# A change to a kernel

A Trainium2 kernel in raw Bass. Each change is traced through the code before it is run; then its result is given, and at the end why.

## The inputs

From the reference program:

~~~python
kernel_name = 'mk_seq_preln_d2_jaxref_r8_393f93'
~~~

The reference program's inputs, by name, type and shape:

~~~text
L0_attn_x: float32 [16, 512, 128]
L0_attn_w_dw: float32 [128, 3]
L0_attn_w_pw: float32 [128, 128]
L0_attn_w_qkv: float32 [384, 128]
L0_attn_w_o: float32 [128, 128]
L0_attn_w_gate: float32 [128, 128]
L0_attn_b_gate: float32 [128]
L0_attn_ln_g: float32 [128]
L0_attn_ln_b: float32 [128]
L0_attn_w_moe_gate: float32 [4, 128]
L0_attn_w1: float32 [4, 512, 128]
L0_attn_b1: float32 [4, 512]
L0_attn_w2: float32 [4, 128, 512]
L0_attn_b2: float32 [4, 128]
L0_ffn_gate_w: float32 [8, 128]
L0_ffn_expert_w1: float32 [8, 128, 256]
L0_ffn_expert_w2: float32 [8, 256, 128]
L0_ffn_ln_gamma: float32 [128]
L0_ffn_ln_beta: float32 [128]
L1_attn_Wq: float32 [128, 128]
L1_attn_Wk: float32 [128, 128]
L1_attn_Wv: float32 [128, 128]
L1_ffn_wr: float32 [128, 8]
L1_ffn_br: float32 [8]
L1_ffn_w1: float32 [8, 128, 512]
L1_ffn_b1: float32 [8, 512]
L1_ffn_w2: float32 [8, 512, 128]
L1_ffn_b2: float32 [8, 128]
~~~

## The kernel

This version passes the check below. Parts that the changes do not touch are left out, as marked.

~~~python
from contextlib import ExitStack
from dataclasses import dataclass
import numpy as np
import concourse.bass as bass
from concourse import mybir
F32 = mybir.dt.float32
F32R = mybir.dt.float32r
BF16 = mybir.dt.bfloat16
I32 = mybir.dt.int32
U32 = mybir.dt.uint32
ALU = mybir.AluOpType
ACT = mybir.ActivationFunctionType
AX = mybir.AxisListType
P = 128
BATCHES = 16
SEQ = 512
CT = SEQ // P
TOKENS = BATCHES * SEQ
TILES = TOKENS // P
# ... lines 20 to 23 left out
LN_EPS = 1e-5
ROW = (132, 260)
# ... lines 26 to 30 left out
DEPTH = 8
# ... lines 32 to 36 left out
class SimpleWhere:
    index: object
    row: object
    jump: object
    passed: object
    limit: object
    back: object
# ... lines 44 to 51 left out
        WCOLS[name] = (at, at + n)
        at += n
    return at
NW = _columns()
CCOLS = {}
def _const_columns():
    at = 0
    for name, n in [("ident", P), ("cos", SEQ), ("sin", SEQ), ("tri", P), ("block", P),
                    ("heads", HEADS), ("before", P), ("ids", TILES), ("iota", EXPERTS),
                    ("region", EXPERTS), ("slots", NSLOT)]:
        CCOLS[name] = (at, at + n)
        at += n
    return at
NCONST = _const_columns()
def program(nc, x, xt, wsmall, consts, w1t, w2t, wr0, wr1, out):
    rows_dram = [nc.dram_tensor(f"rows{i}", (ROWS, ROW[i]), F32, kind="Internal").ap() for i in range(2)]
    gates_dram = nc.dram_tensor("gates", (MOE, TILES, P), F32, kind="Internal").ap()
    z_dram = nc.dram_tensor("z_rows", (2, SEQ), F32, kind="Internal").ap()
    den_dram = nc.dram_tensor("den_rows", (HEADS, CT, P), F32, kind="Internal").ap()
    mid_dram = nc.dram_tensor("mid", (NSLOT * SLOT, P), F32, kind="Internal").ap()
    with ExitStack() as ctx:
        def sb(name, shape, dt=F32):
            return ctx.enter_context(nc.sbuf_tensor(name, shape, dt))
        X = sb("X", [P, TILES, P])
        W = sb("W", [P, NW])
        C = sb("C", [P, NCONST])
        before = sb("before", [P, P], BF16)
        ones = sb("ones", [P, P], BF16)
        minus_half = sb("minus_half", [P, CT])
        eps = sb("eps", [P, CT])
# ... lines 82 to 88 stand in the diff
        def w(name):
            a, b = WCOLS[name]
            return W[:, a:b]
        def c(name):
            a, b = CCOLS[name]
            return C[:, a:b]
        scattered = [[ctx.enter_context(nc.semaphore(f"scattered{layer}_{u}")) for u in range(RINGS[layer])] for layer in range(2)]
        stored = [[ctx.enter_context(nc.semaphore(f"stored{layer}_{u}")) for u in range(DEPTH)] for layer in range(2)]
        shared = dict(nc=nc, X=X, w=w, c=c, PS=PS, before=before, ones=ones,
                      minus_half=minus_half, eps=eps, scratch=scratch)
        slots = dict(slot_row=slot_row, slot_expert=slot_expert, where=where)
        with ExitStack() as front, ExitStack() as sems:
            H = front.enter_context(nc.sbuf_tensor("H", [P, TOKENS], F32))
            LG = front.enter_context(nc.sbuf_tensor("LG", [P, TILES * MOE], F32))
            raw1 = front.enter_context(nc.sbuf_tensor("raw1", [P, MOE * 512], F32))
            w1_in = [sems.enter_context(nc.semaphore(f"w1_in{q}")) for q in range(MOE)]
            attention_front(sems=sems, wsmall=wsmall, consts=consts, W=W, C=C, x=x, xt=xt, z_dram=z_dram, den_dram=den_dram, H=H, LG=LG, raw1=raw1, w1_in=w1_in, w1t=w1t, **shared)
            mixture(sems=sems, H=H, LG=LG, raw1=raw1, w1_in=w1_in, gates_dram=gates_dram, w2t=w2t, rows=rows_dram[0], scattered=scattered[0], **slots, **shared)
        clear_semaphores(nc)
        with ExitStack() as sems:
            routed(0, sems=sems, rows=rows_dram[0], weights=wr0, dest=mid_dram, stored=stored[0], **slots, **shared)
            softmax_attention(sems=sems, mid=mid_dram, rows=rows_dram[1], scattered=scattered[1], **slots, **shared)
            routed(1, sems=sems, rows=rows_dram[1], weights=wr1, dest=out, stored=stored[1], **slots, **shared)
def clear_semaphores(nc):
    nc.all_engine_barrier(sem_only=True)
    used = sorted(nc.released_uncleared_semaphores)
    nc.gpsimd.sem_clear(range(used[0], used[-1] + 1))
    nc.all_engine_barrier(sem_only=True)
def after_previous(eng, sem, b, per=1):
    if not (isinstance(b, int) and b == 0):
        eng.wait_ge(sem, b * per)
# ... lines 120 to 122 left out
def attention_front(nc, sems, X, w, c, PS, before, ones, minus_half, eps, scratch, H, LG, raw1, w1_in, w1t, wsmall, consts, W, C, x, xt, z_dram, den_dram):
    with ExitStack() as ctx:
        def sb(name, shape, dt=F32):
            return ctx.enter_context(nc.sbuf_tensor(name, shape, dt))
        def sem(name):
            return sems.enter_context(nc.semaphore("a_" + name))
# ... lines 129 to 196 left out
        def diagonal(t, u, tile):
            base = t[:, u, tile, 0, 0:1]
            ap = [list(base.ap[0]), [P + HD, 4], [4 * HD, 4], [1, HD]]
            return bass.AP(tensor=base.tensor, offset=base.offset, ap=ap)
        XT = X[:, :, :].rearrange("p t d -> p (t d)")
        def columns(t, b):
            return t[:, bass.ds(b * SEQ, SEQ)]
        def final(c_):
            return isinstance(c_, int) and c_ == BATCHES - 1
        def tokens(b, t):
            return H[:, bass.ds(b * SEQ + t * P, P)]
# ... lines 208 to 224 left out
        def _(sp):
            def load(b):
                after_previous(sp, x_in, b, 16)
                src = x[bass.ds(b, 1), :, :].rearrange("o (c p) d -> p (o c) d", p=P)
                sp.dma_start(columns(H, b).rearrange("p (c d) -> p c d", c=CT), src).then_inc(x_in, 16)
                sp.dma_start(columns(XT, b), xt[:, bass.ds(b * SEQ, SEQ)]).then_inc(xt_in, 16)
# ... lines 231 to 259 left out
        def _(pool):
# ... lines 261 to 266 left out
            def inverse_deviation(b, stats_ready, mean_var, sums, done, result, ready, offset, offset_ready, used, below, per=1):
# ... lines 268 to 270 left out
                nc.gpsimd.tensor_tensor(sums[:, :], mean_var[:, :, 1], eps[:, 0:CT], ALU.add).then_inc(done, 1)
                pool.wait_ge(done, b + 1)
                nc.gpsimd.tensor_tensor(result, sums[:, :], minus_half[:, :], ALU.pow).then_inc(ready, 1)
# ... lines 274 to 279 left out
            def shift_z(b):
                pool.wait_ge(scaled, b + 1)
                nc.gpsimd.tensor_tensor(x2c[:, :], x2c[:, :], sb2[:, 1, :], ALU.add).then_inc(z_ready, 1)
            def mask_last(b, t):
                pool.wait_ge(raw_ready, 4 * b + t + 1)
                last = am[:, 3, :].rearrange("p (g q) -> p g q", g=4)
                nc.gpsimd.tensor_tensor(last, last, c("tri").unsqueeze(1).to_broadcast([P, 4, P]),
                                        ALU.mult).then_inc(last_ready, 1)
            def keep_x1(b, u):
                after_previous(pool, x2_step, b, 2)
                after_previous(pool, carried, b)
                nc.gpsimd.tensor_tensor(carrier[:, :], minus_half[:, :], minus_half[:, :], ALU.mult).then_inc(carried, 1)
# ... lines 292 to 298 left out
            def sum_rotated(f, n):
                pool.wait_ge(qk_read, 2 * f + n + 1)
                nc.gpsimd.tensor_tensor(rot[:, n, 0, :], rot[:, n, 0, :], rot[:, n, 1, :], ALU.add).then_inc(rot_summed, 1)
# ... lines 302 to 333 left out
        def _(pe):
# ... lines 335 to 367 left out
            def scores(b, u, t, f):
# ... lines 369 to 379 left out
                for g in range(4):
                    for j in range(4):
                        rows, cols = slice(32 * j, 32 * j + HD), slice(t * P, (t + 1) * P)
# ... lines 383 to 503 left out
        def _(act):
# ... lines 505 to 535 left out
            def spread_scale2_in(b):
                act.wait_ge(scale2_out, 16 * b + 16)
                after_previous(act, z_ready, b)
                act.dma_start(sb2[:, :, :], z_dram.unsqueeze(0).to_broadcast([P, 2, SEQ])).then_inc(sb2_in, 16)
# ... lines 540 to 578 left out
            def spread_den_in(b):
                act.wait_ge(den_out, 16 * b + 16)
                after_previous(act, wo_psum, b)
                src = den_dram.rearrange("h t p -> h (t p)").unsqueeze(1).to_broadcast([HEADS, HD, SEQ])
# ... lines 583 to 600 left out
            def copy_logits(b, c_):
                act.wait_ge(lg_psum, b + 1)
                bank = 0 if final(c_) and not final(b) else 7
                nc.scalar.activation(LG[:, bass.ds(b * (CT * MOE), CT * MOE)], PS[:, bank, 0:CT * MOE],
# ... lines 605 to 652 left out
        def _(dve):
            nc.vector.memset(ones[:, :], 1.0)
            nc.vector.memset(minus_half[:, :], -0.5)
            nc.vector.memset(scratch[:, 1:2], 0.0)
            nc.vector.memset(eps[:, :], LN_EPS).then_inc(made, 1)
# ... lines 658 to 666 left out
            def rotate(b, n):
# ... lines 668 to 670 left out
                for o in range(2):
                    at, to = slice(64 * o, 64 * o + 64), slice(64 - 64 * o, 128 - 64 * o)
                    ins = nc.vector.tensor_tensor(rot[to, n, 1, :], PS[at, 1 - n, :], c("sin")[at], ALU.mult)
                ins.then_inc(qk_read, 1)
            def phi(b, u, n, dst):
                dve.wait_ge(exp_ready, 2 * b + n + 1)
                after_previous(dve, (q_stacked, k_stacked)[n], b, COPIES)
                nc.vector.scalar_tensor_tensor(dst[:, u, :], ex[:, n, :], 1.0, rot[:, n, 1, :], ALU.min,
                                               ALU.add).then_inc(phi_ready, 1)
            def prefix(b, u):
                dve.wait_ge(phi_ready, 2 * b + 2)
                after_previous(dve, prod_ready, b)
                nc.vector.tensor_tensor_scan(kp[:, :], kphi[:, u, :], kphi[:, u, :], 0.0,
                                             ALU.add, ALU.max).then_inc(kp_ready, 1)
# ... lines 685 to 687 left out
            def invert(b):
                dve.wait_ge(den_psum, b + 1)
                nc.vector.tensor_scalar(den[:, 0, :], PS[:, 6, P:P + CT * HEADS], 1e-6, None, ALU.add).then_inc(den_step, 1)
# ... lines 691 to 693 left out
            def mask_scores(b, t):
                for j in range(3):
# ... lines 696 to 700 left out
                    nc.vector.tensor_tensor(am[:, j, :].rearrange("p (g q) -> p g q", g=4),
                                            PS[:, 1 + j, :].rearrange("p (g q) -> p g q", g=4),
                                            c("tri").unsqueeze(1).to_broadcast([P, 4, P]), ALU.mult).then_inc(am_ready, 1)
# ... lines 704 to 707 left out
            def close(b):
# ... lines 709 to 711 left out
                nc.vector.scalar_tensor_tensor(x2T[:, :], th[:, :], 1.0, PS[:, 7, :], ALU.add, ALU.mult).then_inc(x2_step, 1)
                dve.wait_ge(x2_step, 2 * b + 1)
                dve.wait_ge(x1_copied, b + 1)
                nc.vector.tensor_tensor(x2T[:, :], x2T[:, :], x1c[:, :], ALU.add).then_inc(x2_step, 1)
# ... lines 716 to 724 left out
            def residual2(b):
                dve.wait_ge(x2_step, 2 * b + 2)
                dve.wait_ge(xt_in, 16 * b + 16)
                nc.vector.tensor_tensor(columns(XT, b), columns(XT, b), x2T[:, :], ALU.add).then_inc(x_added, 1)
            def make_taps():
                dve.wait_ge(consts_in, 16)
                nc.vector.tensor_copy(before[:, :], c("before"))
# ... lines 732 to 735 left out
                nc.vector.scalar_tensor_tensor(taps[:, 2, :], w("pw"), w("dw")[:, 2:3], ident, ALU.mult,
                                               ALU.add).then_inc(taps_made, 1)
# ... lines 738 to 791 left out
def mixture(nc, sems, X, w, c, PS, before, ones, minus_half, eps, scratch, H, LG, raw1, w1_in, gates_dram, w2t, rows, slot_row, slot_expert, where, scattered):
    with ExitStack() as ctx:
        def sb(name, shape, dt=F32):
            return ctx.enter_context(nc.sbuf_tensor("m_" + name, shape, dt))
        def sem(name):
            return sems.enter_context(nc.semaphore("m_" + name))
# ... lines 798 to 802 left out
        gate = sb("gate", [P, MOE, TILES])
        carrier = sb("carrier", [P, CT])
        top = sb("top", [P, TILES])
        total = sb("total", [P, TILES])
# ... lines 807 to 815 left out
        parts = sem("parts")
# ... lines 817 to 825 left out
        routing = Routing(0, ctx, nc, sems, X, w, c, PS, before, ones, minus_half, eps, scratch, rows, slot_row, slot_expert, where,
# ... lines 827 to 867 left out
        def _(sp):
# ... lines 869 to 873 left out
            def one(b, v, p, r, tp, tr):
                if b is not None:
# ... lines 876 to 879 left out
                    src = gates_dram[:, bass.ds(b * CT, CT), :].rearrange("e t p -> e (t p)").unsqueeze(0)
                    sp.dma_start(gb[v][:, :, :], src.to_broadcast([P, MOE, SEQ])).then_inc(gb_in[v], 16)
            over_batches(sp, one)
            routing.sp_padding(sp)
        @block.gpsimd
        def _(pool):
            routing.pool_begin(pool)
            def sums(b, e, v):
                acc = oe[:, total_of(v), :]
                if e == 1:
                    pool.wait_ge(oe_ready, MOE * b + 1)
                    nc.gpsimd.tensor_tensor(carrier[:, :], minus_half[:, :], minus_half[:, :], ALU.mult).then_inc(carried, 1)
                    nc.gpsimd.tensor_tensor(acc, acc, XT[:, bass.ds(b * SEQ, SEQ)], ALU.add).then_inc(with_x, 1)
# ... lines 893 to 896 left out
                nc.gpsimd.tensor_tensor(acc, acc, oe[:, e, :], ALU.add).then_inc(summed, 1)
            def one(b, v, p, r, tp, tr):
# ... lines 899 to 901 left out
                route(routing.pool_inverse_deviation, pool, p, 1 - v, tp)
                if b is not None:
                    sums(b, 1, v)
                route(routing.pool_scatter, pool, r, v, tr)
            over_batches(pool, one)
            routing.pool_end(pool)
        @block.tensor
        def _(pe):
            first = lambda b: isinstance(b, int) and b == 0
            def up(b, v, n):
                if n == 0:
                    pe.wait_ge(parts, 2 * b + 2)
# ... lines 914 to 920 left out
                f = slice(n * P, (n + 1) * P)
# ... lines 922 to 924 left out
            def down(b, n):
# ... lines 926 to 929 left out
                f = slice(n * P, (n + 1) * P)
# ... lines 931 to 941 left out
            def back(b, v):
# ... lines 943 to 947 left out
                routing.pe_scores_columns(pe, b, oe[:, total_of(v), :])
# ... lines 949 to 954 left out
            def one(b, v, p, r, tp, tr):
                for n in range(N):
# ... lines 957 to 965 left out
                    if n == 8:
                        route(routing.pe_count, pe, r, v, tr)
            over_batches(pe, one)
        @block.scalar
        def _(act):
            def high(raw, hi, arrived, q):
                act.wait_ge(arrived[q], 16)
                cols = slice(q * SEQ, (q + 1) * SEQ)
# ... lines 974 to 979 left out
            def copy_back(p):
                act.wait_ge(back_psum, p + 1)
                nc.scalar.activation(X[:, bass.ds(p * CT, CT), :], PS[:, 7, :].rearrange("p (c d) -> p c d", c=CT),
# ... lines 983 to 995 left out
            def one(b, v, p, r, tp, tr):
                for n in range(N):
                    if n == 8 and p is not None:
                        copy_back(p)
                    if n == 7:
                        route(routing.act_exp, act, r, v, tr)
# ... lines 1002 to 1013 left out
            routing.pad(act, range(EXPERTS // 2, EXPERTS))
        @block.vector
        def _(dve):
            def split_first(b, v):
                rows = H[:, bass.ds(b * SEQ, SEQ)]
                nc.vector.tensor_copy(HH[:, v, :], rows).then_inc(parts, 1)
            def split_second(b, v):
                rows = H[:, bass.ds(b * SEQ, SEQ)]
                dve.wait_ge(parts, 2 * b + 1)
                nc.vector.tensor_tensor(HL[:, v, :], rows, HH[:, v, :].bitcast(F32), ALU.subtract).then_inc(parts, 1)
            def low(raw, hi, lo, q, done):
                dve.wait_ge(w_high, done + 1)
                cols = slice(q * SEQ, (q + 1) * SEQ)
# ... lines 1027 to 1029 left out
            wide = lambda a: a.unsqueeze(1).to_broadcast([P, MOE, TILES])
# ... lines 1031 to 1037 left out
            nc.vector.tensor_reduce(total[:, :], gate[:, :, :].rearrange("p e t -> p t e"), AX.X, ALU.add).then_inc(gate_step, 1)
# ... lines 1039 to 1043 left out
            routing.dve_begin(dve)
            def gated(b, e, v):
# ... lines 1046 to 1052 left out
                nc.vector.scalar_tensor_tensor(oe[:, e if e else total_of(v), :], PS[:, 3 + e % 2, :], w("b2")[:, e:e + 1],
                                               gb[v][:, e, :], ALU.add, ALU.mult).then_inc(oe_ready, 1)
            def one(b, v, p, r, tp, tr):
                for n in range(N):
# ... lines 1057 to 1077 left out
                    if n == 3:
                        route(routing.dve_largest, dve, r, v, tr)
                    if n == 4 and more:
                        split_first(b + 1, 1 - v)
                    if n == 5:
                        route(routing.dve_pick, dve, r, v, tr)
                    if n == 6 and more:
                        split_second(b + 1, 1 - v)
                    if n == 9:
                        route(routing.dve_statistics, dve, p, 1 - v, tp)
                    if n == 10:
                        route(routing.dve_place, dve, r, v, tr)
                    if n == 12:
                        route(routing.dve_gate, dve, r, v, tr)
                    if n == 13:
                        route(routing.dve_normalise, dve, p, 1 - v, tp)
            over_batches(dve, one)
            routing.dve_end(dve)
class Routing:
    def __init__(self, layer, ctx, nc, sems, X, w, c, PS, before, ones, minus_half, eps, scratch, rows, slot_row, slot_expert, where,
                 bank, scattered, x_ready):
        self.layer, self.nc, self.X, self.c, self.before, self.ones = layer, nc, X, c, before, ones
        self.minus_half, self.eps, self.scratch, self.rows = minus_half, eps, scratch, rows
        self.slot_row, self.slot_expert, self.where, self.x_ready = slot_row, slot_expert, where, x_ready
# ... lines 1102 to 1106 left out
        def sb(name, shape, dt=F32):
            return ctx.enter_context(nc.sbuf_tensor(f"r{layer}_" + name, shape, dt))
        def sem(name):
            return sems.enter_context(nc.semaphore(f"r{layer}_" + name))
# ... lines 1111 to 1114 left out
        self.row = sb("row", [P, buffers, CT, width])
# ... lines 1116 to 1128 left out
        self.posi = sb("posi", [P, buffers, CT], I32)
# ... lines 1130 to 1140 left out
        self.padi = sb("padi", [P, EXPERTS], I32)
        self.cleared = sem("cleared")
        self.ln = sem("ln")
        self.ln_stats = sem("ln_stats")
        self.ve_done = sem("ve_done")
        self.rstd_ready = sem("rstd_ready")
# ... lines 1147 to 1164 left out
        self.told_done = sem("told_done")
# ... lines 1166 to 1168 left out
    def dve_begin(self, dve):
        nc = self.nc
        nc.vector.tensor_copy(self.base[:, :], self.c("region")).then_inc(self.place_step, 1)
        if not self.layer:
            nc.vector.memset(self.where.index[:, :], 0)
        nc.vector.memset(self.row[:, :, :, P:ROW[self.layer]], 0.0).then_inc(self.place_step, 1)
        dve.wait_ge(self.place_step, 2)
    def dve_statistics(self, dve, b, u, turn):
        nc = self.nc
        wait_apart(dve, nc, self.x_ready, b + 1, self.scratch)
        for t in range(CT):
            xt = self.X[:, bass.ds(b * CT + t, 1), :].rearrange("p o d -> p (o d)")
# ... lines 1181 to 1184 left out
        ins.then_inc(self.ln_stats, 1)
    def dve_normalise(self, dve, b, u, turn):
        nc = self.nc
        dve.wait_ge(self.rstd_ready, b + 1)
        if not isinstance(turn, int) or turn:
            dve.wait_ge(self.scattered[u], 16 * CT * turn)
        for t in range(CT):
            xt = self.X[:, bass.ds(b * CT + t, 1), :].rearrange("p o d -> p (o d)")
            ins = nc.vector.tensor_scalar(self.row[:, u, t, 0:P], xt, self.mv[:, t, 0:1], self.rstd[:, t:t + 1],
                                          ALU.subtract, ALU.mult)
        ins.then_inc(self.xn_ready, 1)
    def dve_shift(self, dve, b, u, turn):
        dve.wait_ge(self.rstd_ready, b + (1 + self.rstd_lag))
# ... lines 1198 to 1200 left out
    def dve_largest(self, dve, b, u, turn):
# ... lines 1202 to 1206 left out
        if self.layer:
            nc.vector.tensor_tensor(self.lg[:, :, :], scores, self.bias.unsqueeze(1).to_broadcast(wide),
                                    ALU.add).then_inc(self.lg_ready, 1)
        else:
            dve.wait_ge(self.rstd_ready, b + 1)
            nc.vector.tensor_tensor(self.lg[:, :, :], scores, self.rstd[:, :].unsqueeze(2).to_broadcast(wide),
# ... lines 1213 to 1217 left out
        if not self.layer:
            wait_apart(dve, nc, self.pick, picks * b + 1, self.scratch)
            nc.vector.scalar_tensor_tensor(self.soft[:, 0, :, :], self.lg[:, :, :], 1.0, self.top[:, :, 0:1].to_broadcast(wide),
                                           ALU.subtract, ALU.subtract).then_inc(self.soft_ready, 1)
    def dve_pick(self, dve, b, u, turn):
# ... lines 1223 to 1235 left out
        for hot in (self.hot32, self.hot):
            ins = nc.vector.tensor_tensor(hot[:, :, :], self.c("iota").unsqueeze(1).to_broadcast(wide),
                                          self.first[:, :].unsqueeze(2).to_broadcast(wide), ALU.is_equal)
        ins.then_inc(self.hot_ready, 1)
    def dve_gate(self, dve, b, u, turn):
# ... lines 1241 to 1248 left out
        nc.vector.tensor_reduce(small[:, 0, :], self.soft[:, 0, :, :], AX.X, ALU.add).then_inc(self.gate_step, 1)
        dve.wait_ge(self.gate_step, 4 * b + 3)
        nc.vector.tensor_scalar(small[:, 1, :], small[:, 0, :], -1e-8 * float(np.e), 1.0, ALU.mult, ALU.add).then_inc(self.gate_step, 1)
        dve.wait_ge(self.gate_step, 4 * b + 4)
        nc.vector.reciprocal(self.row[:, u, :, COL_TV:COL_TV + 1], small[:, 1, :].unsqueeze(2)).then_inc(self.tv_ready, 1)
    def dve_place(self, dve, b, u, turn):
# ... lines 1255 to 1258 left out
        nc.vector.tensor_tensor(place[:, 0, :, :], counts, base[:, :].unsqueeze(1).to_broadcast([P, CT, EXPERTS]),
                                ALU.add).then_inc(self.place_step, 1)
        dve.wait_ge(self.place_step, 4 * b + 3)
        nc.vector.tensor_tensor(place[:, 1, :, :], place[:, 0, :, :], self.hot32[:, :, :], ALU.mult).then_inc(self.place_step, 1)
        nc.vector.tensor_tensor(base[:, :], base[:, :], totals, ALU.add).then_inc(self.place_step, 1)
        dve.wait_ge(self.place_step, 4 * b + 4)
        nc.vector.tensor_reduce(self.pos[:, :], place[:, 1, :, :], AX.X, ALU.add).then_inc(self.place_step, 1)
        dve.wait_ge(self.place_step, 4 * b + 6)
        if not self.layer:
            nc.vector.tensor_copy(self.where.row[:, bass.ds(b * CT, CT)], self.pos[:, :])
        nc.vector.tensor_copy(self.posi[:, u, :], self.pos[:, :]).then_inc(self.pos_ready, 1)
    def dve_end(self, dve):
# ... lines 1271 to 1276 left out
        nc.vector.tensor_tensor(self.over[:, :, :], self.got[:, :].unsqueeze(2).to_broadcast(by_expert),
                                self.slot_at[:, :].unsqueeze(1).to_broadcast(by_expert), ALU.is_gt).then_inc(table, 1)
        dve.wait_ge(table, 3)
        nc.vector.tensor_reduce(self.tiles[:, :], self.over[:, :, :], AX.X, ALU.add).then_inc(table, 1)
        dve.wait_ge(table, 4)
        nc.vector.tensor_tensor_scan(self.ends[:, :], self.tiles[:, :], self.tiles[:, :], 0.0, ALU.add, ALU.max).then_inc(table, 1)
        if not self.layer:
            nc.vector.tensor_scalar(self.where.jump[:, :], self.tiles[:, :], -float(SLOT), float(REGION), ALU.mult, ALU.add)
        nc.vector.tensor_scalar(self.jump[:, :], self.tiles[:, :], -float(SLOT), float(REGION), ALU.mult, ALU.add).then_inc(table, 1)
        dve.wait_ge(table, 6)
        by_slot = [P, NSLOT, EXPERTS]
        nc.vector.tensor_tensor(self.passed[:, :, :], self.c("slots").unsqueeze(2).to_broadcast(by_slot),
                                self.ends[:, :].unsqueeze(1).to_broadcast(by_slot), ALU.is_ge).then_inc(table, 1)
        dve.wait_ge(table, 7)
        nc.vector.tensor_reduce(self.number[:, :], self.passed[:, :, :], AX.X, ALU.add).then_inc(table, 1)
        dve.wait_ge(table, 8)
        nc.vector.tensor_scalar(self.slot_expert[:, :], self.number[:, :], float(EXPERTS - 1), None, ALU.min).then_inc(table, 1)
        nc.vector.tensor_tensor(self.passed[:, :, :], self.passed[:, :, :], self.jump[:, :].unsqueeze(1).to_broadcast(by_slot),
                                ALU.mult).then_inc(table, 1)
        dve.wait_ge(table, 10)
        nc.vector.tensor_reduce(self.skipped[:, :], self.passed[:, :, :], AX.X, ALU.add).then_inc(table, 1)
        dve.wait_ge(table, 11)
        nc.vector.tensor_tensor(self.slot_row[:, :], self.skipped[:, :], self.slot_at[:, :], ALU.add).then_inc(table, 1)
        dve.wait_ge(table, 12)
    def pool_begin(self, pool):
        nc = self.nc
        nc.gpsimd.memset(self.padding[:, :, :], 0.0).then_inc(self.ve_done, 1)
        pool.wait_ge(self.ve_done, 1)
# ... lines 1305 to 1309 left out
    def pool_inverse_deviation(self, pool, b, u, turn):
        nc = self.nc
        pool.wait_ge(self.ln_stats, b + 1)
        nc.gpsimd.tensor_tensor(self.ve[:, :], self.mv[:, :, 1], self.eps[:, 0:CT], ALU.add).then_inc(self.ve_done, 1)
        pool.wait_ge(self.ve_done, b + 2)
        if self.layer:
            after_previous(pool, self.xn_ready, b)
        nc.gpsimd.tensor_tensor(self.rstd[:, :], self.ve[:, :], self.minus_half[:, :], ALU.pow).then_inc(self.rstd_ready, 1)
    def pool_scatter(self, pool, b, u, turn):
# ... lines 1319 to 1324 left out
        after_previous(pool, self.told_done, b)
        nc.gpsimd.tensor_tensor(self.told[:, :], self.minus_half[:, :], self.minus_half[:, :], ALU.mult).then_inc(self.told_done, 1)
        for t in range(CT):
            nc.gpsimd.indirect_dma_start(
                out=self.rows, out_offset=bass.IndirectOffsetOnAxis(ap=self.posi[:, u, t:t + 1], axis=0),
                in_=self.row[:, u, t, :], in_offset=None).then_inc(self.scattered[u], 16)
    def pool_end(self, pool):
        for u in range(self.buffers):
            pool.wait_ge(self.scattered[u], 16 * TILES // self.buffers)
        pool.wait_ge(self.told_done, BATCHES)
    def act_normalise(self, act, b, u, turn):
# ... lines 1336 to 1339 left out
        nc.scalar.activation(self.row[:, u, :, COL_ID:COL_ID + 1], self.c("ids")[:, bass.ds(b * CT, CT)].unsqueeze(2), ACT.Copy)
        for t in range(CT):
            xt = self.X[:, bass.ds(b * CT + t, 1), :].rearrange("p o d -> p (o d)")
            ins = nc.scalar.activation(self.row[:, u, t, 0:P], xt, ACT.Identity, bias=self.shift[:, t:t + 1],
                                       scale=self.rstd[:, t:t + 1])
        ins.then_inc(self.xn_ready, 1)
    def pe_turn(self, pe, b, u, turn):
# ... lines 1347 to 1349 left out
        for t in range(CT):
            mm = nc.tensor.transpose(self.bank[:, t * P:(t + 1) * P], self.row[:, u, t, 0:P], self.c("ident"))
# ... lines 1352 to 1388 left out
    def act_copy_x(self, act, b, u, turn):
        nc = self.nc
        nc.scalar.activation(self.row[:, u, :, COL_X:COL_X + P], self.X[:, bass.ds(b * CT, CT), :], ACT.Copy).then_inc(self.x_copied, 1)
# ... lines 1392 to 1399 left out
    def pad(self, eng, experts):
        eng.wait_ge(self.ends_ready, 1)
        for e in experts:
            end = eng.value_load(self.padi[0:1, e:e + 1], min_val=e * REGION, max_val=e * REGION + TOKENS)
            eng.dma_start(self.rows[bass.ds(end, SLOT), :].rearrange("(n p) r -> p n r", p=P),
                          self.padding[:, :, :]).then_inc(self.padded, 16)
        eng.wait_ge(self.padded, 16 * (SPARE // SLOT + EXPERTS))
def routed(layer, nc, sems, X, w, c, PS, before, ones, minus_half, eps, scratch, rows, weights, dest, slot_row, slot_expert, where, stored):
# ... lines 1408 to 1410 left out
    with ExitStack() as ctx:
        def sb(name, shape, dt=F32):
            return ctx.enter_context(nc.sbuf_tensor(f"f{layer}_" + name, shape, dt))
        def sem(name):
            return sems.enter_context(nc.semaphore(f"f{layer}_" + name))
        row = sb("row", [P, DEPTH, 2, ROW[layer]])
        wt = sb("wt", [P, DEPTH, weights.shape[2]])
# ... lines 1418 to 1432 left out
        token = sb("token", [P, DEPTH, 2], I32)
# ... lines 1434 to 1438 left out
        mv_ready = sem("mv_ready"); ve_done = sem("ve_done"); rstd_ready = sem("rstd_ready")
        xb_ready = sem("xb_ready"); centred_ready = sem("centred_ready")
        w_high = sem("w_high"); w_split = sem("w_split"); x_split = sem("x_split")
        found = sem("found"); res_ready = sem("res_ready"); told_done = sem("told_done")
# ... lines 1443 to 1460 left out
        def _(sp):
            def load(s, u):
                with_weights = layer == 1 or s % 2 == 0
                r = sp.value_load(slot_row[0:1, bass.ds(s, 1)], min_val=0, max_val=ROWS - SLOT)
                if with_weights:
                    e = sp.value_load(slot_expert[0:1, bass.ds(s, 1)], min_val=0, max_val=EXPERTS - 1)
                if since(s, DEPTH):
                    sp.wait_ge(res_ready, s - (DEPTH - 1))
                sp.dma_start(row[:, u, :, :], rows[bass.ds(r, SLOT), :].rearrange("(p a) r -> p a r", a=2)).then_inc(rows_in[u], 16)
                if with_weights:
                    sp.dma_start(wt[:, u, :], weights[bass.ds(e, 1), :, :].rearrange("o p n -> (o p) n")).then_inc(weights_in[u], 16)
# ... lines 1472 to 1490 left out
        def _(pool):
            def inverse_deviation(s, v):
                pool.wait_ge(mv_ready, s + 1)
                nc.gpsimd.tensor_tensor(ve[:, v, :], mv[:, v, :, 1], eps[:, 0:2], ALU.add).then_inc(ve_done, 1)
                pool.wait_ge(ve_done, s + 1)
                nc.gpsimd.tensor_tensor(rstd[:, v, :], ve[:, v, :], minus_half[:, 0:2], ALU.pow).then_inc(rstd_ready, 1)
            def store(s, u):
                pool.wait_ge(res_ready, s + 1)
                after_previous(pool, told_done, s)
                nc.gpsimd.tensor_tensor(told[:, :], minus_half[:, :], minus_half[:, :], ALU.mult).then_inc(told_done, 1)
                for a in range(2):
                    nc.gpsimd.indirect_dma_start(
                        out=dest, out_offset=bass.IndirectOffsetOnAxis(ap=token[:, u, a:a + 1], axis=0),
# ... lines 1504 to 1514 left out
        def _(pe):
            def turn_rows(s, u, turn):
                pe.wait_ge(rows_in[u], 16 * (turn + 1))
                for a in range(2):
                    mm = nc.tensor.transpose(PS[:, u % 2, a * P:(a + 1) * P], row[:, u, a, 0:P], ident)
                mm.then_inc(xT_psum, 1)
            def up(s, u, turn):
                pe.wait_ge(weights_in[u], 16 * (turn + 1))
                if layer:
# ... lines 1524 to 1526 left out
                    for f in range(chunks):
                        bank, half = divmod(f, 2)
                        to = PS[:, 2 + 2 * v + bank, half * SLOT:(half + 1) * SLOT]
                        cols = slice(f * P, (f + 1) * P)
# ... lines 1531 to 1562 left out
        def _(act):
            def load_weights(s, u):
                e = act.value_load(slot_expert[0:1, bass.ds(s, 1)], min_val=0, max_val=EXPERTS - 1)
                if since(s, DEPTH):
                    act.wait_ge(out_psum, s - (DEPTH - 1))
                act.dma_start(wt[:, u, :], weights[bass.ds(e, 1), :, :].rearrange("o p n -> (o p) n")).then_inc(weights_in[u], 16)
# ... lines 1569 to 1588 left out
            def gate(s, u, turn):
# ... lines 1590 to 1593 left out
                for a in range(2):
                    ins = nc.scalar.activation(y[:, v, a, :], PS[:, 6 + v, a * P:(a + 1) * P], ACT.Copy,
                                               scale=row[:, u, a, COL_TV:COL_TV + 1])
# ... lines 1597 to 1610 left out
        def _(dve):
# ... lines 1612 to 1625 left out
            def take_token(s, u, turn):
# ... lines 1627 to 1629 left out
                nc.vector.tensor_copy(token[:, u, :].unsqueeze(2), row[:, u, :, COL_ID:COL_ID + 1])
            def add_x(s, u, turn):
# ... lines 1632 to 1635 left out
                nc.vector.tensor_tensor(xb[:, v, :, :], row[:, u, :, COL_X:COL_X + P],
                                        wt[:, u, B2:B2 + P].unsqueeze(1).to_broadcast([P, 2, P]), ALU.add).then_inc(xb_ready, 1)
                dve.wait_ge(xb_ready, s + 1)
                dve.wait_ge(out_psum, s + 1)
                nc.vector.tensor_tensor(res[:, u, :, :], PS[:, 6 + v, 0:SLOT].rearrange("p (a d) -> p a d", a=2),
                                        xb[:, v, :, :], ALU.add).then_inc(res_ready, 1)
            def find_tokens(dve):
                by_tile = [P, TILES, EXPERTS]
                nc.vector.tensor_scalar(where.limit[:, :], c("region"), float(REGION), None, ALU.add).then_inc(found, 1)
                dve.wait_ge(found, 1)
                nc.vector.tensor_tensor(where.passed[:, :, :], where.row[:, :].unsqueeze(2).to_broadcast(by_tile),
                                        where.limit[:, :].unsqueeze(1).to_broadcast(by_tile), ALU.is_ge).then_inc(found, 1)
                dve.wait_ge(found, 2)
                nc.vector.tensor_tensor(where.passed[:, :, :], where.passed[:, :, :],
                                        where.jump[:, :].unsqueeze(1).to_broadcast(by_tile), ALU.mult).then_inc(found, 1)
                dve.wait_ge(found, 3)
                nc.vector.tensor_reduce(where.back[:, :], where.passed[:, :, :], AX.X, ALU.add).then_inc(found, 1)
                dve.wait_ge(found, 4)
                nc.vector.tensor_tensor(where.index[:, 0:TILES], where.row[:, :], where.back[:, :], ALU.subtract).then_inc(found, 1)
# ... lines 1655 to 1665 left out
            def close(s, u, turn):
# ... lines 1667 to 1675 left out
                dve.wait_ge(rstd_ready, s + 1)
                for a in range(2):
                    ins = nc.vector.scalar_tensor_tensor(res[:, u, a, :], centred[:, v, a, :], rstd[:, v, a:a + 1],
                                                         w("beta"), ALU.mult, ALU.add)
# ... lines 1680 to 1700 left out
def softmax_attention(nc, sems, X, w, c, PS, before, ones, minus_half, eps, scratch, mid, rows, slot_row, slot_expert, where, scattered):
    with ExitStack() as ctx:
        def sb(name, shape, dt=F32):
            return ctx.enter_context(nc.sbuf_tensor("s_" + name, shape, dt))
        def sem(name):
            return sems.enter_context(nc.semaphore("s_" + name))
        qk = sb("qk", [P, P])
        st = sb("st", [P, CT, 6])
        mv_both = sb("mv", [P, 2, CT, 2])
        ve_both = sb("ve", [P, 2, CT])
        rstd_both = sb("rstd", [P, 2, CT])
        mv, rstd = mv_both[:, 0, :, :], rstd_both[:, 0, :]
# ... lines 1713 to 1717 left out
        where_now = sb("where_now", [P, 2, CT], I32)
# ... lines 1719 to 1726 left out
        located = sem("located"); told_done = sem("told_done"); added = sem("added"); qk_psum = sem("qk_psum"); qk_ready = sem("qk_ready")
        ln = sem("ln"); ln_stats = sem("ln_stats"); ve_done = sem("ve_done"); rstd_ready = sem("rstd_ready")
        xn_ready = sem("xn_ready"); xT_psum = sem("xT_psum"); xT_ready = sem("xT_ready")
        y_psum = sem("y_psum"); y_ready = sem("y_ready"); v_psum = sem("v_psum"); v_ready = sem("v_ready")
        score_psum = sem("score_psum"); max_ready = sem("max_ready"); prob_ready = sem("prob_ready")
        pT_psum = sem("pT_psum"); pT_ready = sem("pT_ready"); out_psum = sem("out_psum")
        inv_done = sem("inv_done"); x_ready = sem("x_ready")
        block = ctx.enter_context(nc.Block(no_gpsimd_drain=True))
        ident = c("ident")
        routing = Routing(1, ctx, nc, sems, X, w, c, PS, before, ones, minus_half, eps, scratch, rows, slot_row, slot_expert, where,
                          bank=7, scattered=scattered, x_ready=x_ready)
        routing.mv, routing.rstd, routing.rstd_ready, routing.rstd_lag = mv_both[:, 1, :, :], rstd_both[:, 1, :], rstd_ready, 3
        OUT = (6, 1)
        LOOP = (6, 14)
        STEPS = (-3, BATCHES + 3)
        def over_steps(eng, step):
            for b in range(STEPS[0], LOOP[0]):
                step(b, b % 2, b % 4, (b - 2) // 4)
            with eng.Fori(0, (LOOP[1] - LOOP[0]) // 4) as i:
                for k in range(4):
                    step(i * 4 + (LOOP[0] + k), (LOOP[0] + k) % 2, (LOOP[0] + k) % 4, i + 1)
            for b in range(LOOP[1], STEPS[1]):
                step(b, b % 2, b % 4, (b - 2) // 4)
        def exists(b):
            return not isinstance(b, int) or 0 <= b < BATCHES
        def tile(b, t, lag):
            b, t = (b, t - lag) if t >= lag else (b + (-1), t - lag + CT)
            return (b, t) if exists(b) else None
        def not_first(b, t, n):
            return not isinstance(b, int) or CT * b + t >= n
        @block.sync
        def _(sp):
            routing.sp_padding(sp)
        @block.gpsimd
# ... lines 1761 to 1767 stand in the diff
                        pool.wait_ge(xn_ready, b + 2)
                if exists(b + (-1)):
# ... lines 1770 to 1784 stand in the diff
                    nc.gpsimd.indirect_dma_start(
                        out=G[:, u, t, :], out_offset=None, in_=mid,
                        in_offset=bass.IndirectOffsetOnAxis(ap=where_now[:, u, t:t + 1], axis=0)).then_inc(fetched[u], 16)
            def step(b, u, ring, turn):
                if exists(b + 3):
                    fetch(b + 3, 1 - u)
                ending = isinstance(b, int) and b == BATCHES
                if ending:
                    inverse_deviations(b)
                if exists(b + (-3)):
                    routing.pool_scatter(pool, b + (-3), (ring - 3) % 4, None)
                if (exists(b + 2) or exists(b + (-1))) and not ending:
                    inverse_deviations(b)
            routing.pool_begin(pool)
            over_steps(pool, step)
            routing.pool_end(pool)
        @block.tensor
        def _(pe):
            nc.tensor.matmul(PS[:, 1, 0:P], w("q1"), w("k1"), start=True, stop=True).then_inc(qk_psum, 1)
            def turn_xn(b):
                pe.wait_ge(xn_ready, b + 1)
                after_previous(pe, v_ready, b)
                for t in range(CT):
                    mm = nc.tensor.transpose(PS[:, 0, t * P:(t + 1) * P], xn[:, t, :], ident)
                mm.then_inc(xT_psum, 1)
            def project(b, u):
                pe.wait_ge(xT_ready, b + 1)
                pe.wait_ge(qk_ready, 1)
                nc.tensor.matmul(PS[:, 0, :], qk[:, :], xT[:, u, :], start=True, stop=True).then_inc(y_psum, 1)
            def values(b, u):
                pe.wait_ge(y_ready, b + 1)
# ... lines 1816 to 1843 left out
            def step(b, u, ring, turn):
                for t in range(CT):
                    if exists(b):
# ... lines 1847 to 1850 left out
                    if t == 1 and exists(b + 1):
                        turn_xn(b + 1)
                    if t == 2 and exists(b + (-2)):
                        routing.pe_turn(pe, b + (-2), (ring - 2) % 4, None)
                    if t == 3 and exists(b + (-2)):
                        routing.pe_scores(pe, b + (-2), u, None)
# ... lines 1857 to 1859 left out
                    if t == 0 and exists(b + (-3)):
                        routing.pe_count(pe, b + (-3), 1 - u, None)
                    if t == 2 and exists(b + 1):
                        project(b + 1, 1 - u)
                    if t == 3 and exists(b + 1):
# ... lines 1865 to 1867 left out
        def _(act):
# ... lines 1869 to 1883 left out
                    act.wait_ge(inv_done, b + (-1))
                nc.scalar.activation(prob[:, t % 2, :], PS[:, 2 + t % 2, :], ACT.Exp, bias=nmax[:, t:t + 1],
                                     accum_out=total[:, u, t:t + 1]).then_inc(prob_ready, 1)
            def copy_p(b, t):
                act.wait_ge(pT_psum, CT * b + t + 1)
                if not_first(b, t, 2):
                    act.wait_ge(out_psum, CT * b + (t - 1))
                nc.scalar.activation(probT[:, t % 2, :], PS[:, 4 + t % 2, :], ACT.Copy).then_inc(pT_ready, 1)
            def step(b, u, ring, turn):
                for t in range(CT):
                    lagging = tile(b, t, 1)
                    if lagging:
                        copy_p(*lagging)
                    if exists(b):
                        exps(b, u, t)
                    if t == 0 and exists(b + (-2)):
                        routing.act_normalise(act, b + (-2), (ring - 2) % 4, turn)
                    if t == 1 and exists(b + 1):
                        copy_x(b + 1, 1 - u)
                    if t == 2 and exists(b + (-2)):
                        routing.act_copy_xT(act, b + (-2), u, None)
                    if t == 2 and exists(b + 1):
                        copy_y(b + 1, 1 - u)
                    if t == 3 and exists(b + (-2)):
                        routing.act_copy_x(act, b + (-2), (ring - 2) % 4, None)
                    if t == 3 and exists(b + 1):
                        copy_v(b + 1, 1 - u)
            over_steps(act, step)
            routing.pad(act, range(EXPERTS // 2, EXPERTS))
        @block.vector
# ... lines 1914 to 1923 stand in the diff
                wait_apart(dve, nc, ln, CT * b + CT, apart[:, 1:2])
                for t in range(CT):
                    ins = nc.vector.bn_aggr(mv[:, t, :], st[:, t, :])
                ins.then_inc(ln_stats, 1)
            def normalise(b):
                dve.wait_ge(rstd_ready, b + 1)
                after_previous(dve, xT_psum, b)
                for t in range(CT):
                    xt = X[:, bass.ds(b * CT + t, 1), :].rearrange("p o d -> p (o d)")
                    ins = nc.vector.tensor_scalar(xn[:, t, :], xt, mv[:, t, 0:1], rstd[:, t:t + 1],
                                                  ALU.subtract, ALU.mult)
                ins.then_inc(xn_ready, 1)
            def largest(b, t):
                dve.wait_ge(score_psum, CT * b + t + 1)
                nc.vector.tensor_reduce(nmax[:, t:t + 1], PS[:, 2 + t % 2, :], AX.X, ALU.max,
                                        negate=True).then_inc(max_ready, 1)
            def residual(b, u):
                dve.wait_ge(prob_ready, CT * b + CT)
                nc.vector.reciprocal(inverse[:, :], total[:, u, :]).then_inc(inv_done, 1)
                dve.wait_ge(inv_done, b + 1)
                dve.wait_ge(out_psum, CT * b + CT)
                for t in range(CT):
                    xt = X[:, bass.ds(b * CT + t, 1), :].rearrange("p o d -> p (o d)")
                    ins = nc.vector.scalar_tensor_tensor(xt, PS[:, OUT[u], t * P:(t + 1) * P], inverse[:, t:t + 1], xt,
                                                         ALU.mult, ALU.add)
                ins.then_inc(x_ready, 1)
            def step(b, u, ring, turn):
                for t in range(CT):
                    if exists(b):
                        largest(b, t)
                    if t == 0 and exists(b + 1):
                        normalise(b + 1)
                    if t == 0 and exists(b + (-2)):
                        routing.dve_shift(dve, b + (-2), u, None)
                    if t == 1 and exists(b + (-3)):
                        routing.dve_place(dve, b + (-3), (ring - 3) % 4, None)
                    if t == 1 and exists(b + (-1)):
                        residual(b + (-1), 1 - u)
                    if t == 2 and exists(b + 2):
                        stats(b + 2, u)
                    if t == 2 and exists(b + (-1)):
                        routing.dve_statistics(dve, b + (-1), 1 - u, None)
                    if t == 3 and exists(b + (-2)):
                        routing.dve_largest(dve, b + (-2), u, None)
                        routing.dve_pick(dve, b + (-2), u, None)
            routing.dve_begin(dve)
            over_steps(dve, step)
            routing.dve_end(dve)
def _stacked_rows():
    p = np.arange(P)
    return 32 * (p % 4) + HD * (p % 64 // 16) + 2 * (p % 16 // 4) + p // 64
def _constants():
    t = {}
    p = np.arange(P)
    nat = _stacked_rows()
    t["ident"] = np.eye(P)
    inv_freq = (np.float32(1.0) / np.power(np.float32(10000.0), np.arange(0, HD, 2, dtype=np.float32) / np.float32(HD))).astype(np.float32)
    theta = np.arange(SEQ, dtype=np.float32)[None, :] * inv_freq[(nat % HD) // 2][:, None]
    t["cos"] = np.cos(theta)
    t["sin"] = np.sin(theta) * np.where(nat % 2 == 0, 1.0, -1.0)[:, None]
    t["tri"] = p[:, None] <= p[None, :]
    t["before"] = p[:, None] < p[None, :]
    t["block"] = nat[:, None] // HD == p[None, :] // HD
    t["heads"] = nat[:, None] // HD == np.arange(HEADS)[None, :]
    t["ids"] = p[:, None] + P * np.arange(TILES)[None, :]
    t["iota"] = np.broadcast_to(np.arange(EXPERTS), (P, EXPERTS))
    t["region"] = np.broadcast_to(REGION * np.arange(EXPERTS), (P, EXPERTS))
    t["slots"] = np.broadcast_to(np.arange(NSLOT), (P, NSLOT))
    return np.concatenate([np.asarray(t[n], np.float32) for n in CCOLS], axis=1)
def _layout(i):
    qkv = i["L0_attn_w_qkv"]
    nat = _stacked_rows()
    col = lambda a: a.reshape(-1, 1)
    rows = lambda a: np.broadcast_to(a, (P, a.shape[-1]))
    t = {
# ... lines 1999 to 2009 left out
    def experts(w1, w2, *more):
        f = w2.shape[1] // P
# ... lines 2012 to 2019 left out
def kernel(**inputs):
# ... lines 2021 to 2024 left out
    args = {n: nc.dram_tensor(n, a.shape, mybir.dt.from_np(a.dtype), kind="ExternalInput").ap() for n, a in arrays.items()}
# ... lines 2026 to 2029 left out
~~~

## The check

Each version is built for the chip and then run in the instruction-level simulator with its race detector on. The run must end, and the outputs must be finite and agree with the reference within bounds. A version can fail by a data race, a semaphore race, a deadlock, NaN or inf, wrong values, a read of memory that it has not written, or a refusal by the build. The simulator fills memory that was never written with NaN and refuses most reads of bytes that still belong to an earlier tile.

## Change 1, to the kernel above

~~~diff
--- before.py
+++ after.py
@@ -82,7 +82,7 @@
         scratch = sb("scratch", [P, 2])
         slot_row = sb("slot_row", [P, NSLOT], I32)
         slot_expert = sb("slot_expert", [P, NSLOT], I32)
-        where = SimpleWhere(index=sb("where_index", [P, TILES + CT], I32), row=sb("where_row", [P, TILES]),
+        where = SimpleWhere(index=sb("where_index", [P, TILES + 2 * CT], I32), row=sb("where_row", [P, TILES]),
                             jump=sb("where_jump", [P, EXPERTS]), passed=sb("where_passed", [P, TILES, EXPERTS]),
                             limit=sb("where_limit", [P, EXPERTS]), back=sb("where_back", [P, TILES]))
         PS = ctx.enter_context(nc.psum_tensor("PS", [P, 8, 512], F32))
@@ -1761,7 +1761,6 @@
         def _(pool):
             def inverse_deviations(b):
                 parts = slice(0 if exists(b + 2) else 1, 2 if exists(b + (-1)) else 1)
-                shape = [P, parts.stop - parts.start, CT]
                 if exists(b + 2):
                     pool.wait_ge(ln_stats, b + 3)
                     if not isinstance(b, int) or b >= -1:
@@ -1770,15 +1769,10 @@
                     pool.wait_ge(routing.ln_stats, b)
                     if not isinstance(b, int) or b >= 2:
                         pool.wait_ge(routing.xn_ready, b + (-1))
-                nc.gpsimd.tensor_tensor(ve_both[:, parts, :], mv_both[:, parts, :, 1],
-                                        eps[:, 0:CT].unsqueeze(1).to_broadcast(shape), ALU.add).then_inc(ve_done, 1)
-                pool.wait_ge(ve_done, b + 3)
-                nc.gpsimd.tensor_tensor(rstd_both[:, parts, :], ve_both[:, parts, :],
-                                        minus_half[:, :].unsqueeze(1).to_broadcast(shape), ALU.pow).then_inc(rstd_ready, 1)
+                nc.gpsimd.tensor_scalar(rstd_both[:, parts, :], mv_both[:, parts, :, 1], LN_EPS, -0.5, ALU.add, ALU.pow).then_inc(rstd_ready, 1)
             def fetch(b, u):
                 if not isinstance(b, int) or b >= 2:
                     pool.wait_ge(added, b + (-1))
-                nc.gpsimd.tensor_copy(where_now[:, u, :], where.index[:, bass.ds(b * CT, CT)]).then_inc(located, 1)
                 pool.wait_ge(located, b + 1)
                 nc.gpsimd.tensor_tensor(told[:, :], minus_half[:, :], minus_half[:, :], ALU.mult).then_inc(told_done, 1)
                 for t in range(CT):
@@ -1914,10 +1908,15 @@
         def _(dve):
             dve.wait_ge(qk_psum, 1)
             nc.vector.tensor_copy(qk[:, :], PS[:, 1, 0:P]).then_inc(qk_ready, 1)
+            def locate(b, u):
+                nc.vector.tensor_copy(where_now[:, u, :], where.index[:, bass.ds(b * CT, CT)]).then_inc(located, 1)
+            for b in range(2):
+                locate(b, b)
             def stats(b, u):
                 dve.wait_ge(fetched[u], 8 * CT * b + 8 * CT * (2 - u))
                 xb = X[:, bass.ds(b * CT, CT), :]
                 nc.vector.tensor_tensor(xb, xb, G[:, u, :, :], ALU.add).then_inc(added, 1)
+                locate(b + 2, u)
                 wait_apart(dve, nc, added, b + 1, apart[:, 0:1])
                 for t in range(CT):
                     nc.vector.bn_stats(st[:, t, :], X[:, bass.ds(b * CT + t, 1), :].rearrange("p o d -> p (o d)")).then_inc(ln, 1)
~~~

### Trace

1. Hunks in order.
   - `where.index` grows from 68 to 72 int32 columns.
   - In `inverse_deviations`, `shape` goes. The add into `ve_both`, `pool.wait_ge(ve_done, b + 3)` and the pow become one Pool `tensor_scalar` from `mv_both` to `rstd_both`, incrementing `rstd_ready`.
   - In `fetch`, the Pool copy into `where_now`, which incremented `located`, goes; the wait on `located` stays.
   - In the vector block, `locate` is added, called for batches 0 and 1 and then inside `stats(b, u)` for b+2.

2. Is `where.index` in bounds and written? The last `stats` is b=15, because step 14 has `exists(16)` false. It calls `locate(17, 1)` on columns 68..71 of 72. `nc.vector.memset(self.where.index[:, :], 0)` in layer 0 covers all 72, and `find_tokens` writes 0..63. Growth is 16 bytes per partition. Both writers precede this block. Closed.

3. May `locate(b + 2, u)` overwrite `where_now[:, u]` while gather b still reads it? `stats(b, u)` begins with a wait on `fetched[u]`: b=0 gives 64, b=1 gives 32+32=64, b=2 gives 128, b=15 gives 480+32=512, which is 8 fetches of 64. Four DMAs of 16 per batch have then landed fully. The next fetch in that slot, b+2, waits `added >= b+1`, so it cannot fill the count early. The wait is exact.

4. Counts of `located`. The two early calls make 2, and `stats(b)` makes b+3. `fetch(0)` needs 1, `fetch(1)` 2, `fetch(2)` 3 (from `stats(0)` in vector step -2, whose gather was issued in Pool step -3). A middle trip, `fetch(9)`, needs 10 from `stats(7)`. In the loop b is symbolic, so step 13 also issues `fetch(16)`; it needs 17, given by `stats(14)` in vector step 12. No cycle. All increments come from the vector queue, so a wait meets one sequence only. `locate(17)` writes slot 1, while fetch 16 reads slot 0.

5. Is the new `tensor_scalar` legal? Its operands are fp32 SBUF slices `[P, parts, CT]`, with stride 2 on the input and two immediates. Pool may use SBUF. The old pow ran on this engine as a `tensor_tensor`. The Trainium skill does not list Pool's pow forms; nothing printed refuses one. Adding 1e-5 then raising to -0.5 gives the same value. A small doubt about the build remains.

6. Does losing the `ve_done` wait expose `rstd_both` or `mv_both`? Call `inverse_deviations(b)` brings `rstd_ready` to b+3.
   - `mv` is overwritten by `stats(b+3)` in step b+1, after `normalise(b+2)` waited `rstd_ready >= b+3`.
   - `rstd` is overwritten after `pool.wait_ge(xn_ready, b + 2)`, whose `normalise(b+1)` needed `rstd_ready >= b+2`, the previous write.
   - The routing half: `dve_shift(b-1)` in step b+1 waits (b-1)+4 = b+3 before `dve_statistics` writes its `mv`.
   - In the tail, `dve_shift(15)` waits 19, made by call 16.
   This part holds.

7. The removed Pool copy did one more thing. It was a Pool instruction whose own completion Pool waited for, right before `nc.gpsimd.tensor_tensor(told[:, :], ...)`. Its wait therefore followed the previous write of `told` on that queue. Which wait now orders two successive writes of `told`?

8. First trips. Pool step -3 does `fetch(0)`: `located >= 1`, write `told`, issue four gathers. `inverse_deviations(-3)` is skipped, since batches -1 and -4 do not exist, and there is no scatter. Pool step -2 does `fetch(1)`: no `added` wait since b<2, then `located >= 2`. Both early `locate` calls come from the vector engine and depend on no Pool instruction of this fetch. The second write of `told` follows with no wait on `told_done` or on any later Pool completion. The `rstd` wait comes only after it.

9. Middle trip, from `told(b+3)` in step b to `told(b+4)` in step b+1. The waits before the latter reach back thus:
   - `added >= b+3` and `located >= b+5` both come from `stats(b+2)`, which needed gathers b+2 and, through `normalise(b+1)`, call b-1 of `inverse_deviations`, issued before `told(b+3)`.
   - `ln_stats >= b+3` and `xn_ready >= b+2` reach the same point.
   - `pool_scatter(b-3)` waits, on `self.told_done`, for the dummy write of `self.told` in the previous step's `pool_scatter`.
   None covers `told(b+3)`. The old code had two covering waits, `ve_done` and `located`; the first is gone, and the second stays but no longer counts a Pool instruction.

10. Does queue order on Pool suffice? The Trainium skill's GPSIMD page says consecutive Pool instructions are no barrier between the cores, and that completion gates only what waits on the semaphore. Each core rewrites its own partitions, so real bytes would likely agree. The check, however, looks for ordering. The kernel guards this pattern elsewhere: `after_previous(pool, self.told_done, b)` in `pool_scatter`, `after_previous(pool, told_done, s)` in `store`, and `after_previous(pool, carried, b)` in `keep_x1`, where the only hazard is a rewrite of a dummy tile. In `fetch` the copy's wait had that role.

11. The new neighbours on the vector queue: `locate` touches neither X nor `st`, and `wait_apart` on `added` still precedes `bn_stats`. Two early writes to different slots of `where_now` do not overlap.

12. Weighing: indices, counts, slot reuse and `rstd` are covered. What remains is the write after write of `told` on Pool, present on every schedule from fetch 0 to fetch 1 onward. If the detector demands a semaphore there, as the guards elsewhere suggest, the version should stop with a data race. If it accepts in-order Pool writes, the version should pass; the legality of Pool pow in `tensor_scalar` is a lesser risk.

Verdict before the run: it fails with a data race (chance of passing: 36 in 100).

### Result

The version was refused by the build.

~~~text
AssertionError: tensor_scalar on nc.gpsimd: op0=add and op1=pow must each be one of bypass, add, subtract, mult, max, min, is_equal, is_gt, is_ge, is_le, is_lt, the Pool engine's TENSOR_SCALAR op set (neuron-cc: NCC_IXCG966 "Instruction engine check failed (Pool)"; a bit-vector op pair is a Vector-engine-only form there, NCC_IBIR766). not_equal and the bit-vector ops run on nc.vector.tensor_scalar; divide, pow, mod and abs_max on neither engine's tensor_scalar
  line 1793, in _: over_steps(pool, step)
  line 1744, in over_steps: step(b, b % 2, b % 4, (b - 2) // 4)
  line 1791, in step: inverse_deviations(b)
  line 1772, in inverse_deviations: nc.gpsimd.tensor_scalar(rstd_both[:, parts, :], mv_both[:, parts, :, 1], LN_EPS, -0.5, ALU.add, ALU.pow).then_inc(rstd_ready, 1)
~~~

## Trying a fix

The message refuses `op1=pow` in a Pool `tensor_scalar`; `op0=add` is in its list. The call chain ends at line 1772, the fused line the change put in `inverse_deviations`, reached first at step -2. Vector's `tensor_scalar` refuses pow too, so moving the line there is no cure. The kernel's other pows are Pool `tensor_tensor` forms, which built. The repair restores that form for this pair: an add into `ve_both`, the `ve_done` wait at b+3 (call -2 makes count 1), then pow. `locate` stays on the vector queue. The refusal hid the gap of steps 7 to 10: `fetch(1)` rewrites `told` before any `inverse_deviations`, so the `ve_done` wait cannot cover it. A wait for b earlier `told_done` increments goes in `fetch`, as `store` has.

~~~diff
--- before.py
+++ after.py
@@ -1762,4 +1762,5 @@
             def inverse_deviations(b):
                 parts = slice(0 if exists(b + 2) else 1, 2 if exists(b + (-1)) else 1)
+                shape = [P, parts.stop - parts.start, CT]
                 if exists(b + 2):
                     pool.wait_ge(ln_stats, b + 3)
@@ -1770,9 +1771,14 @@
                     if not isinstance(b, int) or b >= 2:
                         pool.wait_ge(routing.xn_ready, b + (-1))
-                nc.gpsimd.tensor_scalar(rstd_both[:, parts, :], mv_both[:, parts, :, 1], LN_EPS, -0.5, ALU.add, ALU.pow).then_inc(rstd_ready, 1)
+                nc.gpsimd.tensor_tensor(ve_both[:, parts, :], mv_both[:, parts, :, 1],
+                                        eps[:, 0:CT].unsqueeze(1).to_broadcast(shape), ALU.add).then_inc(ve_done, 1)
+                pool.wait_ge(ve_done, b + 3)
+                nc.gpsimd.tensor_tensor(rstd_both[:, parts, :], ve_both[:, parts, :],
+                                        minus_half[:, :].unsqueeze(1).to_broadcast(shape), ALU.pow).then_inc(rstd_ready, 1)
             def fetch(b, u):
                 if not isinstance(b, int) or b >= 2:
                     pool.wait_ge(added, b + (-1))
                 pool.wait_ge(located, b + 1)
+                after_previous(pool, told_done, b)
                 nc.gpsimd.tensor_tensor(told[:, :], minus_half[:, :], minus_half[:, :], ALU.mult).then_inc(told_done, 1)
                 for t in range(CT):
~~~

The restored pair built in the passing kernel, and its counts are unchanged. Fetches 0 to b-1 make exactly b increments of `told_done`, so the new wait is met by earlier Pool work and adds no cycle; the extra `fetch(16)` waits for 16. The `located` counts and the reuse of `where_now` recount as safe. What weighs against a pass is an ordering on Pool or a left-out line that the removed copy also served. Chance of passing: 88 in 100.

The patched version passed the check.

The pass confirms that the Pool `tensor_tensor` pow builds and that `locate` runs with the `located` counts that change 1 gave it; the patched version was not run on a chip. The patch cures the refusal but gives up the fusion: two Pool instructions and a wait return. No run tested the `told_done` wait alone, so the gap of steps 7 to 10 is not proven; with the `ve_done` wait back, only `fetch(1)` lacked cover.

## Why change 1 failed

The rule that decides the case comes from the build's own check: both operations of a Pool `tensor_scalar` must be in its fixed set, and pow is outside it. The refusal comes while the instructions are emitted, and its message names only `op0` and `op1`: shapes, memory and semaphores play no part in it. Before the change, the pow was a `tensor_tensor` with `minus_half` as a tensor operand, a form the check accepts.

On a chip. The build refuses this version, so no program exists and nothing reaches a chip.

The trace in hindsight. Step 5 went wrong. It wrote "nothing printed refuses one" and took the old `tensor_tensor` pow as support, without checking whether the operation is allowed in the new instruction form. The printed code gave a hint. Outside the changed line, every printed `ALU.pow` is a Pool `tensor_tensor`, after a separate add, and its exponent comes from the tile `minus_half`, filled with -0.5. No other printed `tensor_scalar` uses pow. Step 12 then ranked this build question below the race.

The race that step 12 forecast was never put to the detector, since the build stopped first and the patched version adds `after_previous(pool, told_done, b)` in `fetch`. Step 9 also said that none of the waits covers `told(b+3)` without noting that lines of `pool_scatter` are left out. The counts in steps 3, 4 and 6 hold on recount.

To carry over. When a change puts an ALU operation into another instruction form, such as a fused `tensor_scalar`, check each operation against the set allowed for that form on that engine. `pow` being accepted in a Pool `tensor_tensor` does not make it legal in `tensor_scalar`.
